# A change to a kernel

A Trainium2 kernel in Tile for eight cores. Each change is traced through the code before it is run; then its result is given, and at the end why.

## The reference

~~~python
import numpy as np
import jax
import jax.numpy as jnp
def _softmax(x, axis=-1):
    return jax.nn.softmax(x, axis=axis)
def _gelu(x):
    return jax.nn.gelu(x, approximate=True)
def _silu(x):
    return jax.nn.silu(x)
def _sigmoid(x):
    return jax.nn.sigmoid(x)
def _layernorm(x, axis=-1, eps=1e-05):
    m = jnp.mean(x, axis=axis, keepdims=True)
    v = jnp.var(x, axis=axis, keepdims=True)
    return (x - m) / jnp.sqrt(v + eps)
def _scatter_add(tgt, idx, src, axis=0):
    return tgt.at[idx].add(src)
def _segment_sum(src, seg, n):
    return jax.ops.segment_sum(src, seg, n)
kernel_name = 'mk_prb_d1_jaxref_r4_a7c8ca'
def setup_float32(seed: int=0):
    np.random.seed(seed)
    _w = jnp.asarray
    def _L0_attn_setup():
        import jax, jax.numpy as jnp
        import numpy as np
        B, T, D_IN, D_PROJ, D_OUT, MEM = (8, 512, 256, 256, 256, 40)
        def _fsmn_memory(p, memory_weights):
            M = memory_weights.shape[0] - 1
            b, t, d = p.shape
            rhs = memory_weights[1:][::-1].T[:, None, :]
            lhs = jnp.pad(p.transpose(0, 2, 1), ((0, 0), (0, 0), (M - 1, 0)))
            band = jax.lax.conv_general_dilated(lhs, rhs, window_strides=(1,), padding='VALID', feature_group_count=d, dimension_numbers=('NCH', 'OIH', 'NCH')).transpose(0, 2, 1)
            cs = jnp.cumsum(p, axis=1)
            band_sum = cs - jnp.pad(cs, ((0, 0), (M, 0), (0, 0)))[:, :t]
            total = cs[:, -1:]
            return band + memory_weights[0] * (total - band_sum)
        key = jax.random.key(0)
        k1, k2, k3, k4 = jax.random.split(key, 4)
        x = jax.random.normal(k1, (B, T, D_IN), dtype=jnp.float32)
        lim1 = np.sqrt(6.0 / (D_IN + D_PROJ))
        lim2 = np.sqrt(6.0 / (D_PROJ + D_OUT))
        limm = np.sqrt(6.0 / (MEM + 1 + D_PROJ))
        W1 = jax.random.uniform(k2, (D_IN, D_PROJ), minval=-lim1, maxval=lim1, dtype=jnp.float32)
        W2 = jax.random.uniform(k3, (D_PROJ, D_OUT), minval=-lim2, maxval=lim2, dtype=jnp.float32)
        mw = jax.random.uniform(k4, (MEM + 1, D_PROJ), minval=-limm, maxval=limm, dtype=jnp.float32)
        mw = mw.at[0].set(0.0)
        bias1 = jnp.ones((D_PROJ,), dtype=jnp.float32)
        bias2 = jnp.ones((D_OUT,), dtype=jnp.float32)
        return {'input_data': x, 'W1': W1, 'bias1': bias1, 'W2': W2, 'bias2': bias2, 'memory_weights': mw}
    _L0_attn_in = _L0_attn_setup()
    def _L0_ffn_setup():
        import jax, jax.numpy as jnp
        import numpy as np
        THRESH_FACTOR = 0.7
        def ternary_quantize(w):
            delta = THRESH_FACTOR * jnp.mean(jnp.abs(w))
            return jnp.where(w > delta, 1.0, jnp.where(w < -delta, -1.0, 0.0)).astype(w.dtype)
        key = jax.random.key(0)
        k1, k2, k3 = jax.random.split(key, 3)
        B, S, D_IN, D_OUT = (8, 1024, 256, 256)
        inp = {'input': jax.random.normal(k1, (B, S, D_IN), dtype=jnp.float32), 'weight': jax.random.normal(k2, (D_OUT, D_IN), dtype=jnp.float32) * (1.0 / np.sqrt(D_IN)), 'alpha': jnp.ones((1,), dtype=jnp.float32), 'bias': jax.random.normal(k3, (D_OUT,), dtype=jnp.float32) * (1.0 / np.sqrt(D_IN))}
        return inp
    _L0_ffn_in = _L0_ffn_setup()
    _d = {'L0_attn_input_data': _L0_attn_in['input_data'], 'L0_attn_W1': _L0_attn_in['W1'], 'L0_attn_bias1': _L0_attn_in['bias1'], 'L0_attn_W2': _L0_attn_in['W2'], 'L0_attn_bias2': _L0_attn_in['bias2'], 'L0_attn_memory_weights': _L0_attn_in['memory_weights'], 'L0_ffn_weight': _L0_ffn_in['weight'], 'L0_ffn_alpha': _L0_ffn_in['alpha'], 'L0_ffn_bias': _L0_ffn_in['bias']}
    _x0 = _d['L0_attn_input_data']
    _d['L0_attn_input_data'] = jax.random.normal(jax.random.fold_in(jax.random.key(0), 1), (2, 2048, 256), dtype=_x0.dtype)
    del _x0
    return _d
def reference_float32(L0_attn_input_data, L0_attn_W1, L0_attn_bias1, L0_attn_W2, L0_attn_bias2, L0_attn_memory_weights, L0_ffn_weight, L0_ffn_alpha, L0_ffn_bias):
    def _L0_attn_ref(input_data, W1, bias1, W2, bias2, memory_weights):
        import jax, jax.numpy as jnp
        import numpy as np
        B, T, D_IN, D_PROJ, D_OUT, MEM = (8, 512, 256, 256, 256, 40)
        def _fsmn_memory(p, memory_weights):
            M = memory_weights.shape[0] - 1
            b, t, d = p.shape
            rhs = memory_weights[1:][::-1].T[:, None, :]
            lhs = jnp.pad(p.transpose(0, 2, 1), ((0, 0), (0, 0), (M - 1, 0)))
            band = jax.lax.conv_general_dilated(lhs, rhs, window_strides=(1,), padding='VALID', feature_group_count=d, dimension_numbers=('NCH', 'OIH', 'NCH')).transpose(0, 2, 1)
            cs = jnp.cumsum(p, axis=1)
            band_sum = cs - jnp.pad(cs, ((0, 0), (M, 0), (0, 0)))[:, :t]
            total = cs[:, -1:]
            return band + memory_weights[0] * (total - band_sum)
        p = jnp.matmul(input_data, W1) + bias1
        p = _fsmn_memory(p, memory_weights)
        return jnp.matmul(p, W2) + bias2
    def _L0_ffn_ref(input, weight, alpha, bias):
        import jax, jax.numpy as jnp
        import numpy as np
        THRESH_FACTOR = 0.7
        def ternary_quantize(w):
            delta = THRESH_FACTOR * jnp.mean(jnp.abs(w))
            return jnp.where(w > delta, 1.0, jnp.where(w < -delta, -1.0, 0.0)).astype(w.dtype)
        w_ternary = ternary_quantize(weight)
        w_eff = w_ternary * alpha
        out = jnp.einsum('bsd,od->bso', input, w_eff) + bias
        return out
    x = L0_attn_input_data
    xn = _layernorm(x, axis=-1)
    x = x + _L0_attn_ref(xn, L0_attn_W1, L0_attn_bias1, L0_attn_W2, L0_attn_bias2, L0_attn_memory_weights) + _L0_ffn_ref(xn, L0_ffn_weight, L0_ffn_alpha, L0_ffn_bias)
    return x
_drawn_inputs = setup_float32
def setup_float32(seed=0):
    import zlib
    import numpy as np
    out = dict(_drawn_inputs(seed))
    spreads = {'L0_attn_bias1': (1.0, 0.6), 'L0_attn_bias2': (1.0, 0.6)}
    factors = {'L0_ffn_bias': 8.0}
    for name, (base, spread) in spreads.items():
        noise = np.random.default_rng([zlib.crc32(name.encode()), seed]).standard_normal(out[name].shape)
        drawn = base * np.exp(spread * noise) if base else spread * noise
        out[name] = jnp.asarray(drawn.astype(out[name].dtype))
    for name, factor in factors.items():
        out[name] = (out[name] * factor).astype(out[name].dtype)
    return out
def setup_inputs():
    return {k: jnp.asarray(v).astype(jnp.bfloat16) for k, v in setup_float32(0).items()}
def reference(**inputs):
    out = reference_float32(**{k: v.astype(jnp.float32) for k, v in inputs.items()})
    return jax.tree.map(lambda v: v.astype(jnp.bfloat16), out)
~~~

## The kernel

This version passes the check below.

~~~python
import ml_dtypes
import numpy as np
import concourse.bass as bass
from concourse import mybir
from concourse.libnrt import (
    PhysicalAddress,
    get_dma_mask_from_physical,
    logical_to_physical_core_id,
)
ET = mybir.EngineType
AF = mybir.ActivationFunctionType
ALU = mybir.AluOpType
BF = mybir.dt.bfloat16
F32 = mybir.dt.float32
TOK = 512
T = 2048
D = 256
N = 128
HALO = 39
S0 = N - HALO
S1 = 256 - 2 * S0
WIN = {
    0: (((4, "h"), (0, "o")), 0, S0),
    1: (((0, "a"), (1, "b")), S0, S1),
    2: (((1, "f"),), S0 + S1, S0),
    3: (((1, "h"), (2, "o")), 256, S0),
    4: (((2, "a"), (3, "b")), 256 + S0, S1),
    5: (((3, "f"),), 256 + S0 + S1, S0),
}
ORDER = (1, 2, 3, 0)
def _tables():
    tau = np.arange(N)
    k = np.arange(64)
    ang = 2 * np.pi * np.outer(tau, k) / N
    F = np.zeros((N, N))
    F[:, :64] = np.cos(ang)
    F[:, 64:] = -np.sin(ang)
    F[:, 64] = (-1.0) ** tau
    t_out = np.arange(HALO, N)
    ango = 2 * np.pi * np.outer(k, t_out) / N
    G = np.zeros((N, S0))
    G[:64] = 2 / N * np.cos(ango)
    G[64:] = -2 / N * np.sin(ango)
    G[0] = 1 / N
    G[64] = ((-1.0) ** t_out) / N
    GS = np.zeros((N, S0))
    GS[1:64] = G[65:]
    GS[65:] = -G[1:64]
    def rows(lo, src):
        t = np.zeros((N, src.shape[1]))
        t[lo : lo + len(src)] = src
        return t
    j = np.arange(40)
    A = np.concatenate([np.cos(2 * np.pi * np.outer(j, k) / N)] * 2, 1)
    B = np.concatenate([-np.sin(2 * np.pi * np.outer(j, k) / N)] * 2, 1)
    A[:, 64] = (-1.0) ** j
    B[:, 0] = 0
    B[:, 64] = 0
    def chan(f):
        return rows(0, np.concatenate([-f.sum(0)[None], f]))
    vec = np.zeros((N, 2))
    vec[0] = (T / 4 - 10, 1)
    vec[1:41, 0] = 0.25
    parts = [
        {"f": F, "id": np.eye(N)},
        {"fa": chan(A), "fb": chan(B), "vec": vec, "a": rows(S0 - HALO, F[: N - S0 + HALO]), "b": rows(0, F[N - S0 + HALO :][:HALO])},
        {"g": G, "gs": GS, "h": rows(S0, F[:HALO]), "o": rows(0, F[HALO:])},
    ]
    rk = np.zeros((8, 10, 2 * N))
    dpad = -F[:HALO].sum(0)
    for r in range(8):
        rk[r, 4 * (r // 4) : 4 * (r // 4) + 4, :N] = 1
        rk[r, 8:10, :N] = 1
        if r % 4 == 0:
            rk[r, 0, N:] = dpad
    bf = ml_dtypes.bfloat16
    where = {}
    tabs = []
    for i, p in enumerate(parts):
        c = 0
        for name, t in p.items():
            where[name] = (i, c, t.shape[1])
            c += t.shape[1]
        tabs.append(np.concatenate(list(p.values()), 1).astype(bf))
    return tabs, where, rk.astype(bf)
def input_shard_spec():
    return {}
def _phys(arm, rank):
    base = arm.logical - arm.logical % 8
    return logical_to_physical_core_id(base + rank, arm.node_id_4, trn_type="TRN2")
def kernel(tc, ins, outs):
    nc = tc.nc
    x = ins["L0_attn_input_data"][:, :, :]
    out = outs[0][:, :, :]
    tabs, where, rk_np = _tables()
    tab_d = [nc.inline_tensor(t, name=f"fsmn_tab{i}") for i, t in enumerate(tabs)]
    rk_d = nc.inline_tensor(rk_np, name="fsmn_rk")
    zero_d = nc.inline_tensor(np.zeros((HALO, D), ml_dtypes.bfloat16), name="fsmn_zero")
    def halves(ap):
        return ap.rearrange("(n p) f -> p n f", p=128)
    with (
        tc.sbuf_pool(name="sbuf", bufs=1) as pool,
        tc.psum_pool(name="pxh", bufs=2) as pxh,
        tc.psum_pool(name="pp", bufs=2) as ppp,
        tc.psum_pool(name="py", bufs=2) as pyp,
        tc.psum_pool(name="pm", bufs=1) as pmp,
        tc.manual_schedule(engines={ET.PE, ET.Activation, ET.DVE, ET.Pool, ET.SP}),
    ):
        xt = pool.tile([128, 5, D], BF, name="xt")
        tab_s = [pool.tile([128, t.shape[1]], BF, name=f"tab{i}") for i, t in enumerate(tabs)]
        wf = pool.tile([128, 2, D], BF, name="wf")
        w1 = pool.tile([128, 2, D], BF, name="w1")
        w2 = pool.tile([128, 2, D], BF, name="w2")
        mwb = pool.tile([128, D], BF, name="mwb")
        b1p = pool.tile([128, D], BF, name="b1p")
        rk = pool.tile([128, 2 * N], BF, name="rk")
        al = pool.tile([128, 1], BF, name="al")
        sall = pool.tile([128, D], BF, name="sall")
        every = pool.tile([128, 8, 4, D], BF, name="every")
        def tab(name, lo=0, n=None):
            i, c, size = where[name]
            return tab_s[i][:, c + lo : c + lo + (n or size)]
        ident = tab("id")
        oneb = pool.tile([128, D], BF, name="oneb")
        nc.vector.memset(oneb[:], 1.0)
        nc.vector.memset(b1p[:], 0.0)
        nc.vector.memset(sall[:], 0.0)
        with tc.collective(
            replica_groups=[list(range(8))], shared_outs=[sall[0:8, :], every[:]], sems=9
        ) as cc:
            eps = pool.tile([128, 1], F32, name="eps")
            nc.vector.memset(eps[:], 1e-5)
            nc.vector.memset(mwb[:], 0.0)
            nc.vector.memset(xt[:, 4, :], 0.0)
            nc.vector.memset(rk[:], 0.0)
            dl = pool.tile([128, 128], F32, name="dl")
            nc.vector.memset(dl[:], 0.7 / (D * D))
            fac = pool.tile([128, 3], BF, name="fac")
            nc.vector.memset(fac[:, 0:1], 2.0)
            nc.vector.memset(fac[:, 1:2], -1.0)
            nc.vector.memset(fac[:, 2:3], 1.0)
            warm = pool.tile([128, 1], F32, name="warm")
            nc.scalar.activation(warm[:], eps[:], AF.Sqrt)
            for arm in tc.SwitchCoreId(engines=[ET.SP], n=256):
                r = arm.logical % 8
                b, base = r // 4, (r % 4) * TOK
                def tiles(lo, hi):
                    return x[b, base + lo * 128 : base + hi * 128, :].rearrange("(n p) f -> p n f", p=128)
                nc.sync.dma_start(out=xt[:, 0:2, :], in_=tiles(0, 2))
                nc.sync.dma_start(out=xt[:, 2:4, :], in_=tiles(2, 4))
                nc.sync.dma_start(out=tab_s[0][:], in_=tab_d[0][:, :])
                nc.sync.dma_start(out=wf[:], in_=halves(ins["L0_ffn_weight"][:, :]))
                nc.sync.dma_start(out=mwb[0:41, :], in_=ins["L0_attn_memory_weights"][:, :])
                nc.sync.dma_start(out=tab_s[1][:], in_=tab_d[1][:, :])
                nc.sync.dma_start(out=w1[:], in_=halves(ins["L0_attn_W1"][:, :]))
                nc.sync.dma_start(out=w2[:], in_=halves(ins["L0_attn_W2"][:, :]))
                nc.sync.dma_start(out=tab_s[2][:], in_=tab_d[2][:, :])
                halo = x[b, base - HALO : base, :] if r % 4 else zero_d[:, :]
                nc.sync.dma_start(out=xt[S0:, 4, :], in_=halo)
                nc.sync.dma_start(out=rk[0:10, :], in_=rk_d[r, :, :])
            nc.gpsimd.dma_start(out=b1p[0:1, :], in_=ins["L0_attn_bias1"][None, :])
            alpha = ins["L0_ffn_alpha"][None, :]
            nc.gpsimd.dma_start(
                out=al[:], in_=bass.AP(tensor=alpha.tensor, offset=alpha.offset, ap=[[0, 128], [1, 1]])
            )
            ms = pmp.tile([128, 8], F32, name="ms", tag="b")
            pf = pmp.tile([128, 2, D], F32, name="pf", tag="a")
            mv = pool.tile([128, 5, 2], F32, name="mv")
            rs = pool.tile([128, 5], F32, name="rs")
            nm = pool.tile([128, 5], F32, name="nm")
            st = [pool.tile([128, 6], F32, name=f"st{t}") for t in range(5)]
            xn = [pool.tile([128, D], BF, name=f"xn{t}") for t in range(5)]
            xs = [pool.tile([128, 2, N], BF, name=f"xs{w}") for w in range(6)]
            z = [pool.tile([128, 2, D], BF, name=f"z{w}") for w in range(6)]
            xnT = pool.tile([128, 2, TOK], BF, name="xnT")
            ys = pool.tile([128, 2, TOK], BF, name="ys")
            ab = pool.tile([128, 2, D], F32, name="ab")
            xh, pw, po, ob, yp = {}, {}, {}, {}, {}
            junk = pyp.tile([128, D], F32, name="junk", tag="y")
            def dummy(n):
                for _ in range(n):
                    nc.tensor.matmul(junk[:], oneb[:, 0:128], oneb[:], start=True, stop=True)
            def bn(t):
                nc.vector.bn_stats(st[t][:], xt[:, t, :])
            def ag(t):
                nc.vector.bn_aggr(mv[:, t, :], st[t][:])
            def sqrt(a, b):
                nc.scalar.activation(rs[:, a:b], mv[:, a:b, 1], AF.Sqrt, bias=eps[:])
            def recip(a, b):
                nc.vector.reciprocal(rs[:, a:b], rs[:, a:b])
            def neg_mean(t):
                nc.vector.scalar_tensor_tensor(
                    nm[:, t : t + 1], mv[:, t, 0:1], -1.0, rs[:, t : t + 1], ALU.mult, ALU.mult
                )
            def norm(t, eng):
                if eng is nc.scalar:
                    nc.scalar.activation(
                        xn[t][:], xt[:, t, :], AF.Identity, bias=nm[:, t : t + 1], scale=rs[:, t : t + 1]
                    )
                else:
                    eng.tensor_scalar(
                        xn[t][:], xt[:, t, :], mv[:, t, 0:1], rs[:, t : t + 1], ALU.subtract, ALU.mult
                    )
            def X(w):
                pieces, _, _ = WIN[w]
                xh[w] = pxh.tile([128, 2, 2, N], F32, name="xh")
                for c in range(2):
                    for i, (tt, name) in enumerate(pieces):
                        nc.tensor.matmul(
                            xh[w][:, 0, c, :],
                            xn[tt][:, c * 128 : (c + 1) * 128],
                            tab(name),
                            start=(i == 0),
                            stop=(i == len(pieces) - 1),
                        )
            def E(w, t):
                for c in range(2):
                    nc.tensor.matmul(
                        xh[w][:, 1, c, :], xn[t][:, c * 128 : (c + 1) * 128], ident, start=True, stop=True
                    )
            def evx(w):
                nc.scalar.activation(xs[w][:], xh[w][:, 0, :, :], AF.Copy)
            def eve(w, t):
                nc.scalar.activation(xnT[:, :, t * 128 : (t + 1) * 128], xh[w][:, 1, :, :], AF.Copy)
            def P(w):
                pw[w] = ppp.tile([128, D], F32, name="pw", tag="pw")
                for c in range(2):
                    nc.tensor.matmul(
                        pw[w][:], xs[w][:, c, :], w1[:, c, :], start=(c == 0), stop=(c == 1 and w > 0)
                    )
                if w == 0:
                    nc.tensor.matmul(pw[w][:], rk[:, N:], b1p[:], start=False, stop=True)
            def Z(w):
                nc.vector.tensor_tensor(
                    z[w][:], pw[w][:, None, :].broadcast_to([128, 2, D]), ab[:], ALU.mult
                )
            def Y(w):
                nj = WIN[w][2]
                yp[w] = pyp.tile([128, 2, S0], F32, name="yp", tag="y")
                for c in range(2):
                    for a, g in enumerate(("g", "gs")):
                        nc.tensor.matmul(
                            yp[w][:, c, 0:nj],
                            z[w][:, a, c * 128 : (c + 1) * 128],
                            tab(g, 0, nj),
                            start=(a == 0),
                            stop=(a == 1),
                        )
            def evy(w):
                _, t0, nj = WIN[w]
                nc.scalar.activation(ys[:, :, t0 : t0 + nj], yp[w][:, :, 0:nj], AF.Copy)
            def out_a(b):
                po[b] = pmp.tile([128, D], F32, name="po", tag="a" if b % 2 else "b")
                tb = slice(b * 128, (b + 1) * 128)
                for c in range(2):
                    nc.tensor.matmul(po[b][:], xnT[:, c, tb], wt[:, c, :], start=(c == 0), stop=False)
            def out_b(b):
                tb = slice(b * 128, (b + 1) * 128)
                for c in range(2):
                    nc.tensor.matmul(po[b][:], ys[:, c, tb], w2[:, c, :], start=False, stop=False)
                nc.tensor.matmul(po[b][:], rk[:, 0:N], sall[:], start=False, stop=True)
            def evo(b):
                ob[b] = every[:, 0, b, :]
                nc.vector.tensor_tensor(ob[b], po[b][:], xt[:, b, :], ALU.add)
            def S(t):
                for c in range(2):
                    nc.tensor.matmul(
                        ms[:, c : c + 1],
                        xn[t][:, c * 128 : (c + 1) * 128],
                        oneb[:, 0:1],
                        start=(t == 1 and c == 0),
                        stop=(t == 3 and c == 1),
                    )
            def R(v, first):
                for c in range(2):
                    nc.tensor.matmul(
                        rr[0:1, :], v[:, c : c + 1], w2[:, c, :], start=(first and c == 0), stop=(not first and c == 1)
                    )
            pd = pyp.tile([128, 8], F32, name="pd", tag="y")
            pt = ppp.tile([128, 2, D], F32, name="pt", tag="pw")
            scol = pool.tile([128, 2], BF, name="scol")
            mwv = pool.tile([128, 6], F32, name="mwv")
            pdv = mwv[:, 2:6].rearrange("p (c k) -> p c k", k=2)
            wq, mw0 = pdv[:, :, 0], pdv[:, :, 1]
            ub = pool.tile([128, 2], BF, name="ub")
            vb = pool.tile([128, 2], BF, name="vb")
            srow = pool.tile([1, D], BF, name="srow")
            sc = pool.tile([128, 4], F32, name="sc")
            wpos = pool.tile([128, 2, D], BF, name="wpos")
            wsum = pool.tile([128, 1], F32, name="wsum")
            wfT = pool.tile([128, 2, D], BF, name="wfT")
            t1 = pool.tile([128, 2, D], BF, name="t1")
            t2 = pool.tile([128, 2, D], BF, name="t2")
            wt = pool.tile([128, 2, D], BF, name="wt")
            dummy(14)
            bn(1)
            bn(0)
            ag(1)
            bn(2)
            ag(0)
            bn(3)
            for ic in range(2):
                for oc in range(2):
                    nc.tensor.matmul(
                        pt[:, ic, oc * 128 : (oc + 1) * 128],
                        wf[:, oc, ic * 128 : (ic + 1) * 128],
                        ident,
                        start=True,
                        stop=True,
                    )
            sqrt(0, 2)
            nc.gpsimd.tensor_scalar(wpos[:], wf[:], 0.0, None, ALU.max)
            nc.gpsimd.dma_start(out=sall[8:9, :], in_=ins["L0_attn_bias2"][None, :])
            nc.gpsimd.dma_start(out=sall[9:10, :], in_=ins["L0_ffn_bias"][None, :])
            ag(2)
            recip(0, 2)
            ag(3)
            neg_mean(0)
            norm(1, nc.vector)
            nc.scalar.activation(wfT[:, 0, :], pt[:, 0, :], AF.Copy)
            sqrt(2, 4)
            norm(0, nc.scalar)
            for k, cf in enumerate(("fa", "fb")):
                nc.tensor.matmul(pf[:, k, :], tab(cf), mwb[:], start=True, stop=True)
            recip(2, 4)
            X(2)
            E(2, 1)
            for c in range(2):
                nc.tensor.matmul(
                    pd[:, 4 + 2 * c : 6 + 2 * c],
                    mwb[:, c * 128 : (c + 1) * 128],
                    tab("vec"),
                    start=True,
                    stop=True,
                )
            for c in range(2):
                nc.tensor.matmul(
                    pd[:, 2 + c : 3 + c], b1p[:, c * 128 : (c + 1) * 128], oneb[:, 0:1], start=True, stop=True
                )
            norm(2, nc.vector)
            norm(3, nc.vector)
            evx(2)
            S(1)
            S(0)
            S(2)
            for i, (src, f) in enumerate(((wf, 1), (wpos, 0))):
                for k in range(4):
                    nc.tensor.matmul(
                        pd[:, 0:1],
                        src[:, k // 2, k % 2 * 128 : (k % 2 + 1) * 128],
                        fac[:, f : f + 1],
                        start=(i == 0 and k == 0),
                        stop=(i == 1 and k == 3),
                    )
            S(3)
            nc.vector.tensor_copy(wsum[:], pd[:, 0:1])
            nc.vector.tensor_copy(sc[:, 2:3], al[:])
            nc.vector.tensor_scalar(sc[:, 3:4], al[:], -1.0, None, ALU.mult)
            nc.vector.tensor_copy(mwv[:], pd[:, 2:8])
            nc.vector.tensor_copy(scol[:], ms[:, 0:2])
            nc.vector.tensor_tensor(ub[:], wq, mwv[:, 0:2], ALU.mult)
            nc.tensor.matmul(pd[:, 1:2], dl[:], wsum[:], start=True, stop=True)
            P(2)
            for c in range(2):
                for k in range(2):
                    nc.tensor.matmul(
                        ms[:, 2 + c : 3 + c],
                        w1[:, k, c * 128 : (c + 1) * 128],
                        scol[:, k : k + 1],
                        start=(k == 0),
                        stop=(k == 1),
                    )
            nc.scalar.activation(ab[:], pf[:], AF.Copy)
            nc.vector.tensor_copy(sc[:, 0:1], pd[:, 1:2])
            nc.vector.tensor_scalar(sc[:, 1:2], pd[:, 1:2], -1.0, None, ALU.mult)
            nc.vector.tensor_tensor(vb[:], ms[:, 2:4], mw0, ALU.mult)
            X(1)
            rr = pmp.tile([128, D], F32, name="rr", tag="a")
            R(ub, True)
            R(vb, False)
            nc.scalar.activation(wfT[:, 1, :], pt[:, 1, :], AF.Copy)
            eve(2, 1)
            evx(1)
            Z(2)
            P(1)
            nc.scalar.activation(srow[:], rr[0:1, :], AF.Copy)
            inc = cc.remote_dma_broadcast_einops(
                sall[0:8, :], srow[:], remote_sem=cc.sems[0], repeat="R p f -> S (R p) f"
            )
            cc.wait_inc(cc.sems[0], inc, acquire=[sall[0:8, :]])
            nc.vector.tensor_scalar(t1[:], wfT[:], sc[:, 0:1], sc[:, 2:3], ALU.is_gt, ALU.mult)
            nc.vector.tensor_scalar(t2[:], wfT[:], sc[:, 1:2], sc[:, 3:4], ALU.is_lt, ALU.mult)
            nc.gpsimd.tensor_tensor(wt[:], t1[:], t2[:], ALU.add)
            Z(1)
            X(3)
            E(1, 0)
            E(3, 2)
            Y(2)
            evx(3)
            evy(2)
            eve(1, 0)
            P(3)
            Z(3)
            X(4)
            E(4, 3)
            Y(1)
            evy(1)
            evx(4)
            bn(4)
            out_a(1)
            P(4)
            out_b(1)
            ag(4)
            eve(3, 2)
            sqrt(4, 5)
            Z(4)
            evo(1)
            recip(4, 5)
            X(5)
            evx(5)
            Y(3)
            evy(3)
            norm(4, nc.vector)
            out_a(2)
            P(5)
            eve(4, 3)
            Z(5)
            Y(4)
            evy(4)
            X(0)
            evx(0)
            out_b(2)
            P(0)
            evo(2)
            Z(0)
            out_a(3)
            Y(5)
            evy(5)
            out_b(3)
            evo(3)
            out_a(0)
            Y(0)
            evy(0)
            out_b(0)
            evo(0)
            orows = out.rearrange("a t f -> (a t) f").rearrange("(r t) f -> t r f", r=8)
            for arm in tc.SwitchCoreId(engines=[ET.Pool, ET.SP], n=256):
                r = arm.logical % 8
                dst = _phys(arm, 0)
                if r:
                    mask = get_dma_mask_from_physical(_phys(arm, r), dst)
                    for b in ORDER:
                        cc.remote_dma(
                            every[:, r, b, :],
                            ob[b],
                            remote_sem=cc.sems[1 + 2 * b + (r >= 4)],
                            pid=PhysicalAddress.from_phys(dst).pnc,
                            routing_id=arm.pa.rid,
                            dma_engine_mask=mask,
                        )
                else:
                    cc.wait_entry_barrier(synchronizes=[every[:, 1:8]])
                    for b in ORDER:
                        t0 = b * 128
                        for far, (lo, hi) in enumerate(((0, 4), (4, 8))):
                            n = sum(
                                bin(get_dma_mask_from_physical(_phys(arm, s), dst)).count("1")
                                for s in range(max(lo, 1), hi)
                            )
                            cc.wait_inc(cc.sems[1 + 2 * b + far], n, acquire=[every[:, lo:hi, b, :]])
                            nc.sync.dma_start(out=orows[t0 : t0 + 128, lo:hi, :], in_=every[:, lo:hi, b, :])
~~~

## The check

Each version is built for the chip and then run in the instruction-level simulator with its race detector on. The run must end, and the outputs must be finite and agree with the reference within bounds. A version can fail by a data race, a semaphore race, a deadlock, NaN or inf, wrong values, a read of memory that it has not written, or a refusal by the build. The simulator fills memory that was never written with NaN and refuses most reads of bytes that still belong to an earlier tile. Tile gives a tile its slot at its first write; tiles of one tag take their slots in the order in which the code first writes them, while other ready work may be reordered; a deadlock over slots is found when the kernel is built.

## Change 1, to the kernel above

~~~diff
--- before.py
+++ after.py
@@ -135,10 +135,11 @@
             nc.vector.memset(rk[:], 0.0)
             dl = pool.tile([128, 128], F32, name="dl")
             nc.vector.memset(dl[:], 0.7 / (D * D))
-            fac = pool.tile([128, 3], BF, name="fac")
+            fac = pool.tile([128, 4], BF, name="fac")
             nc.vector.memset(fac[:, 0:1], 2.0)
             nc.vector.memset(fac[:, 1:2], -1.0)
-            nc.vector.memset(fac[:, 2:3], 1.0)
+            nc.vector.memset(fac[:, 2:3], -2.0)
+            nc.vector.memset(fac[:, 3:4], 1.0)
             warm = pool.tile([128, 1], F32, name="warm")
             nc.scalar.activation(warm[:], eps[:], AF.Sqrt)
             for arm in tc.SwitchCoreId(engines=[ET.SP], n=256):
@@ -221,7 +222,9 @@
             def evx(w):
                 nc.scalar.activation(xs[w][:], xh[w][:, 0, :, :], AF.Copy)
             def eve(w, t):
-                nc.scalar.activation(xnT[:, :, t * 128 : (t + 1) * 128], xh[w][:, 1, :, :], AF.Copy)
+                nc.scalar.activation(
+                    xnT[:, :, t * 128 : (t + 1) * 128], xh[w][:, 1, :, :], AF.Identity, scale=nal[:]
+                )
             def P(w):
                 pw[w] = ppp.tile([128, D], F32, name="pw", tag="pw")
                 for c in range(2):
@@ -276,7 +279,8 @@
                     nc.tensor.matmul(
                         rr[0:1, :], v[:, c : c + 1], w2[:, c, :], start=(first and c == 0), stop=(not first and c == 1)
                     )
-            pd = pyp.tile([128, 8], F32, name="pd", tag="y")
+            pd = pyp.tile([128, 6], F32, name="pd", tag="y")
+            pq = pyp.tile([128, 4], F32, name="pq", tag="y")
             pt = ppp.tile([128, 2, D], F32, name="pt", tag="pw")
             scol = pool.tile([128, 2], BF, name="scol")
             mwv = pool.tile([128, 6], F32, name="mwv")
@@ -285,12 +289,12 @@
             ub = pool.tile([128, 2], BF, name="ub")
             vb = pool.tile([128, 2], BF, name="vb")
             srow = pool.tile([1, D], BF, name="srow")
-            sc = pool.tile([128, 4], F32, name="sc")
+            sc = pool.tile([128, 2], F32, name="sc")
+            nal = pool.tile([128, 1], F32, name="nal")
             wpos = pool.tile([128, 2, D], BF, name="wpos")
-            wsum = pool.tile([128, 1], F32, name="wsum")
+            wsum = pool.tile([128, 2], F32, name="wsum")
             wfT = pool.tile([128, 2, D], BF, name="wfT")
             t1 = pool.tile([128, 2, D], BF, name="t1")
-            t2 = pool.tile([128, 2, D], BF, name="t2")
             wt = pool.tile([128, 2, D], BF, name="wt")
             dummy(14)
             bn(1)
@@ -317,17 +321,16 @@
             ag(3)
             neg_mean(0)
             norm(1, nc.vector)
-            nc.scalar.activation(wfT[:, 0, :], pt[:, 0, :], AF.Copy)
             sqrt(2, 4)
             norm(0, nc.scalar)
-            for k, cf in enumerate(("fa", "fb")):
-                nc.tensor.matmul(pf[:, k, :], tab(cf), mwb[:], start=True, stop=True)
+            nc.tensor.matmul(pf[:, 0, :], tab("fa"), mwb[:], start=True, stop=True)
             recip(2, 4)
             X(2)
             E(2, 1)
+            S(1)
             for c in range(2):
                 nc.tensor.matmul(
-                    pd[:, 4 + 2 * c : 6 + 2 * c],
+                    pd[:, 2 + 2 * c : 4 + 2 * c],
                     mwb[:, c * 128 : (c + 1) * 128],
                     tab("vec"),
                     start=True,
@@ -335,32 +338,30 @@
                 )
             for c in range(2):
                 nc.tensor.matmul(
-                    pd[:, 2 + c : 3 + c], b1p[:, c * 128 : (c + 1) * 128], oneb[:, 0:1], start=True, stop=True
+                    pd[:, c : c + 1], b1p[:, c * 128 : (c + 1) * 128], oneb[:, 0:1], start=True, stop=True
                 )
             norm(2, nc.vector)
             norm(3, nc.vector)
             evx(2)
-            S(1)
+            for i, (src, f) in enumerate(((wf, 1), (wpos, 0))):
+                for k in range(4):
+                    nc.tensor.matmul(
+                        pq[:, 0:2],
+                        src[:, k // 2, k % 2 * 128 : (k % 2 + 1) * 128],
+                        fac[:, 2 * f : 2 * f + 2],
+                        start=(i == 0 and k == 0),
+                        stop=(i == 1 and k == 3),
+                    )
             S(0)
             S(2)
-            for i, (src, f) in enumerate(((wf, 1), (wpos, 0))):
-                for k in range(4):
-                    nc.tensor.matmul(
-                        pd[:, 0:1],
-                        src[:, k // 2, k % 2 * 128 : (k % 2 + 1) * 128],
-                        fac[:, f : f + 1],
-                        start=(i == 0 and k == 0),
-                        stop=(i == 1 and k == 3),
-                    )
             S(3)
-            nc.vector.tensor_copy(wsum[:], pd[:, 0:1])
-            nc.vector.tensor_copy(sc[:, 2:3], al[:])
-            nc.vector.tensor_scalar(sc[:, 3:4], al[:], -1.0, None, ALU.mult)
-            nc.vector.tensor_copy(mwv[:], pd[:, 2:8])
+            nc.tensor.matmul(pf[:, 1, :], tab("fb"), mwb[:], start=True, stop=True)
+            nc.scalar.activation(wfT[:], pt[:], AF.Copy)
+            nc.vector.tensor_copy(mwv[:], pd[:])
+            nc.vector.tensor_copy(wsum[:], pq[:, 0:2])
             nc.vector.tensor_copy(scol[:], ms[:, 0:2])
             nc.vector.tensor_tensor(ub[:], wq, mwv[:, 0:2], ALU.mult)
-            nc.tensor.matmul(pd[:, 1:2], dl[:], wsum[:], start=True, stop=True)
-            P(2)
+            nc.vector.tensor_scalar(nal[:], al[:], -1.0, None, ALU.mult)
             for c in range(2):
                 for k in range(2):
                     nc.tensor.matmul(
@@ -370,64 +371,63 @@
                         start=(k == 0),
                         stop=(k == 1),
                     )
+            P(2)
+            X(1)
             nc.scalar.activation(ab[:], pf[:], AF.Copy)
-            nc.vector.tensor_copy(sc[:, 0:1], pd[:, 1:2])
-            nc.vector.tensor_scalar(sc[:, 1:2], pd[:, 1:2], -1.0, None, ALU.mult)
             nc.vector.tensor_tensor(vb[:], ms[:, 2:4], mw0, ALU.mult)
-            X(1)
+            nc.tensor.matmul(pq[:, 2:4], dl[:], wsum[:], start=True, stop=True)
             rr = pmp.tile([128, D], F32, name="rr", tag="a")
             R(ub, True)
             R(vb, False)
-            nc.scalar.activation(wfT[:, 1, :], pt[:, 1, :], AF.Copy)
-            eve(2, 1)
             evx(1)
             Z(2)
+            nc.vector.tensor_copy(sc[:], pq[:, 2:4])
             P(1)
+            eve(2, 1)
             nc.scalar.activation(srow[:], rr[0:1, :], AF.Copy)
             inc = cc.remote_dma_broadcast_einops(
                 sall[0:8, :], srow[:], remote_sem=cc.sems[0], repeat="R p f -> S (R p) f"
             )
             cc.wait_inc(cc.sems[0], inc, acquire=[sall[0:8, :]])
-            nc.vector.tensor_scalar(t1[:], wfT[:], sc[:, 0:1], sc[:, 2:3], ALU.is_gt, ALU.mult)
-            nc.vector.tensor_scalar(t2[:], wfT[:], sc[:, 1:2], sc[:, 3:4], ALU.is_lt, ALU.mult)
-            nc.gpsimd.tensor_tensor(wt[:], t1[:], t2[:], ALU.add)
+            nc.vector.tensor_scalar(t1[:], wfT[:], sc[:, 0:1], None, ALU.is_gt)
             Z(1)
+            nc.vector.scalar_tensor_tensor(wt[:], wfT[:], sc[:, 1:2], t1[:], ALU.is_lt, ALU.subtract)
             X(3)
+            E(3, 2)
             E(1, 0)
-            E(3, 2)
             Y(2)
             evx(3)
+            eve(1, 0)
             evy(2)
-            eve(1, 0)
             P(3)
+            X(4)
+            Y(1)
+            evx(4)
+            evy(1)
+            P(4)
             Z(3)
-            X(4)
-            E(4, 3)
-            Y(1)
-            evy(1)
-            evx(4)
+            out_a(1)
+            eve(3, 2)
             bn(4)
-            out_a(1)
-            P(4)
             out_b(1)
             ag(4)
-            eve(3, 2)
             sqrt(4, 5)
+            evo(1)
             Z(4)
-            evo(1)
-            recip(4, 5)
+            E(4, 3)
             X(5)
             evx(5)
             Y(3)
             evy(3)
+            recip(4, 5)
+            P(5)
+            out_a(2)
             norm(4, nc.vector)
-            out_a(2)
-            P(5)
             eve(4, 3)
             Z(5)
             Y(4)
+            X(0)
             evy(4)
-            X(0)
             evx(0)
             out_b(2)
             P(0)
~~~

### Trace

1. Hunks in order.
   - `fac` grows to 4 columns, memset to 2, -1, -2, 1.
   - `eve` becomes Identity with `scale=nal[:]`.
   - `pd` shrinks to 6 columns, and a new `pq` [128, 4] takes tag "y".
   - `sc` becomes [128, 2], `nal` is new, `wsum` becomes [128, 2], `t2` is gone.
   - The half copy of `wfT` goes, the `pf` matmuls are split, and `S(1)` moves up.
   - `pd` columns shift down by 2, and the sum matmuls now write `pq[:, 0:2]` from `fac[:, 2 * f : 2 * f + 2]`.
   - `wfT` is copied whole, `mwv` reads all of `pd`, and the `dl` matmul writes `pq[:, 2:4]`.
   - `wt` is built by one compare and one `scalar_tensor_tensor` on the vector engine.
   - The X, E, P, Y, Z, eve and evy calls are reordered in the tail.

2. `fac` and its readers. Before, `wf` used column 1 (-1) and `wpos` column 0 (2), so `pd[:, 0:1]` held the sum of 2·max(w,0) − w = |w|. Now (`wf`, f=1) reads `fac[:, 2:4]` and (`wpos`, f=0) reads `fac[:, 0:2]`. The memsets give `fac[:, 0:2]` = (2, -1) and `fac[:, 2:4]` = (-2, 1).
   - i=0, k=0..3: `pq` column 0 receives -2·w and column 1 receives +w, with start at k=0.
   - i=1, k=0..3: column 0 adds 2·max(w,0) and column 1 adds -max(w,0), with stop at k=3.
   - Column 0 = Σ(2·max(w,0) − 2w) = 2·Σmax(−w,0). Column 1 = Σ(w − max(w,0)) = −Σmax(−w,0).
   Is that ±Σ|w|? It is not. Writing A = Σ|w| and B = Σw, column 0 is A − B and column 1 is −(A − B)/2. The pairs needed are (2, -2) for `wpos` and (-1, 1) for `wf`.

3. Does anything later restore the factor of two? `nc.vector.tensor_copy(wsum[:], pq[:, 0:2])` keeps both columns. `nc.tensor.matmul(pq[:, 2:4], dl[:], wsum[:], ...)` multiplies each by the same 0.7/65536. `tensor_copy(sc[:], pq[:, 2:4])` passes them on. So `sc[:, 0:1]` is about delta (B is small beside A), and `sc[:, 1:2]` is about −delta/2. No line rescales it.

4. How large is the effect? The weights are normal with sigma 1/16, so mean |w| is about 0.0499 and delta about 0.035, or 0.56 sigma. `ALU.is_lt` against −0.28 sigma marks weights between −0.56 and −0.28 sigma as −1 where the reference has 0. That is 0.390 − 0.288, about 10% of weights, or 26 of the 256 terms per output. With layer-normed inputs of unit variance the error has standard deviation near 5. The correct ternary product has about 147 nonzero terms, hence deviation near 12. The error is a large fraction of the output.

5. Sign convention of `wt`. `t1` = (w > delta), and `wt` = (w < sc1) − t1, the negated ternary matrix. `eve` scales by `nal` = −alpha, and the product in `out_a` restores the sign. `xnT` has no reader but `out_a`, so `w1`, `w2` and the FSMN path are unaffected. `nal` is written on VectorE from `al` before the first `eve(2, 1)`, under that name. A [128, 1] scale pointer is legal on ScalarE. This part is algebraically right.

6. `wt` operands: `wfT` and `t1` are SBUF tensors starting at partition 0, and `sc[:, 1:2]` does too. The Trainium skill's VectorE page concerns inputs starting in different quadrants, so its hang condition is not met. `wfT[:]` and `pt[:]` are both [128, 2, 256], and `pt` fills one 2 KiB bank.

7. Tag "y", two slots. First writes come in the order `junk`, `pd`, `pq`, `yp[2]`, `yp[1]`, `yp[3]`, `yp[4]`, `yp[5]`, `yp[0]`. `pq` takes `junk`'s slot after `dummy(14)`, which has no later use. `yp[2]` takes `pd`'s slot, whose last read is the `mwv` copy. `yp[1]` takes `pq`'s, whose last read is the `sc` copy before `P(1)`. `yp[3]` needs `evy(2)` and `yp[4]` needs `evy(1)`, both earlier. `yp[5]` needs `evy(3)` and `yp[0]` needs `evy(4)`, also earlier. No cycle appears.

8. Tag "pw": `pt` is released by the whole `wfT` copy, `pw[2]` holds the other slot, and `pw[1]` takes `pt`'s. `pw[3]` needs `Z(2)`, `pw[4]` needs `Z(1)`, `pw[5]` needs `Z(3)` and `pw[0]` needs `Z(4)`. Moving `P(4)` ahead of `Z(3)` is therefore safe.

9. `xh`: `X(3)` needs `evx(2)` and `eve(2, 1)`. `X(4)` needs `evx(1)` and `eve(1, 0)`, the latter now before it. `X(5)` needs `evx(3)` and `eve(3, 2)`; `X(0)` needs `evx(5)`, since `xh[5]` has no E and no eve and is free before `xh[4]`. All stand earlier in the code. The late `E(4, 3)` writes the still held `xh[4]`, and its reader `eve(4, 3)` follows it.

10. Accumulation bits. The PSUM page states that a first matmul clears bits across the bank, not data. Could another start break an open group? `S(1)` still opens `ms`, and its open group shares that bank with no other start before `S(3)`. The `pq[:, 0:2]` group is alone in its bank until stop. `pf[:, 1, :]` starts after `pf[:, 0, :]` is complete, and that data remains. `pd` groups each close at once. `mwv[:, 0:2]` holds the bias columns and `mwv[:, 2:6]` the `vec` pairs, matching `wq` and `mw0`.

11. Tags "a" and "b": `rr` follows the `ab` read of `pf`, `po[1]` follows `srow`, `po[2]` follows the `vb` read of `ms`, `po[3]` follows `evo(1)`, and `po[0]` follows `evo(2)`. The collective lines and semaphore counts are unchanged, and all values stay finite.

12. Weighing: slots, bits, operands and order close. The interleaving of `fac` columns does not, and it gives the lower threshold half its magnitude on every schedule. The forecast is a run that ends with finite outputs that disagree with the reference.

Verdict before the run: it gives wrong values (chance of passing: 3 in 100).

### Result

The version gave wrong values.

~~~text
AssertionError: relative error 3.838860e-01 > 2e-2
assert 0.38388600908286824 < 0.02
~~~

## Trying a fix

Step 2 found this fault, and step 4 its size: the message's relative error of 3.838860e-01 against the bound 2e-2 is the lower threshold `sc[:, 1:2]` at half magnitude. A repair can supply `fac` pairs (2, -2) for `wpos` and (-1, 1) for `wf`.

~~~diff
--- before.py
+++ after.py
@@ -138,6 +138,6 @@
             fac = pool.tile([128, 4], BF, name="fac")
             nc.vector.memset(fac[:, 0:1], 2.0)
-            nc.vector.memset(fac[:, 1:2], -1.0)
-            nc.vector.memset(fac[:, 2:3], -2.0)
+            nc.vector.memset(fac[:, 1:2], -2.0)
+            nc.vector.memset(fac[:, 2:3], -1.0)
             nc.vector.memset(fac[:, 3:4], 1.0)
             warm = pool.tile([128, 1], F32, name="warm")
~~~

Column 0 of `pq` now sums 2·max(w,0) − w = |w|, and column 1 its negative, so `sc` holds delta and −delta and `wt` is the negated ternary matrix. All constants are exact in bfloat16, and no tile, slot or instruction order changes. The failed run reached the comparison, so only a second numerical fault hidden under the large error remains as a risk; the sign carried by `nal` is the likeliest place, and its algebra closes. Chance of passing: 96 in 100.

The patched version passed the check.

The passing check confirms that the two swapped memsets cure the fault; the patched version was not run on a chip. The patch gives up no overlap and no part of the change, and adds no order. The same cure could be made at `fac[:, 2 * f : 2 * f + 2]`, by slicing columns `f` and `f + 2`. The pass bears on the other hunks together, not one by one; a wrong sign carried by `nal` would negate the whole ternary product and fail the comparison.

## Why change 1 failed

A matmul pairs each source with exactly the columns that its slice picks, so both sums are right only if each pair is a coefficient and its negative. The rule comes from the code alone. Before the change a single sum fed delta, and `nc.vector.tensor_scalar(sc[:, 1:2], pd[:, 1:2], -1.0, None, ALU.mult)` made its negative, so the two thresholds could not differ in size. A chip would compute the same wrong thresholds (not run).

The trace in hindsight. The forecast before the change was run was right. Step 2 decided it, with the slices paired to the memsets by hand, and steps 3 and 4 carried it to the output. The claim in step 10 that the open `ms` group meets no other start in its bank before `S(3)` holds: `S(1)` opens the group only through its c = 0 matmul, and the `ms[:, 2 + c : 3 + c]` starts come after `S(3)`. The wrong-value message settles that the build and the run ended, so the slot orders of steps 7 to 9 did not deadlock. The patched version keeps those orders and passes, which agrees with step 5 on the signs of `wt` and `nal`.

To carry over. When a two-column constant table replaces single columns, write out the pair that each slice picks for each source and sum both columns by hand. A near-symmetric input can leave one column looking right while the other is off by a factor of two.
